# A change to a kernel

A Trainium2 kernel in raw Bass. Each change is traced through the code before it is run; then its result is given, and at the end why.

## The inputs

From the reference program:

~~~python
kernel_name = 'mk_adaln_d2_jaxref_r8_d7e0b1'
~~~

The reference program's inputs, by name, type and shape:

~~~text
L0_attn_x: float32 [1, 2048, 128]
L0_attn_W_q: float32 [128, 128]
L0_attn_W_dkv: float32 [128, 32]
L0_attn_W_uk: float32 [32, 128]
L0_attn_W_uv: float32 [32, 128]
L0_attn_W_o: float32 [128, 128]
L0_attn_ln_gamma: float32 [32]
L0_attn_ln_beta: float32 [32]
L0_ffn_Wr: float32 [8, 128]
L0_ffn_W1: float32 [8, 128, 512]
L0_ffn_W2: float32 [8, 512, 128]
L0_c: float32 [1, 128]
L0_wmod: float32 [128, 768]
L1_attn_Wq: float32 [16, 8, 8]
L1_attn_Wk: float32 [16, 8, 8]
L1_attn_Wv: float32 [16, 8, 8]
L1_attn_Wo: float32 [128, 128]
L1_ffn_gate_w: float32 [8, 128]
L1_ffn_expert_gate: float32 [8, 352, 128]
L1_ffn_expert_up: float32 [8, 352, 128]
L1_ffn_expert_down: float32 [8, 128, 352]
L1_ffn_shared_gate: float32 [352, 128]
L1_ffn_shared_up: float32 [352, 128]
L1_ffn_shared_down: float32 [128, 352]
L1_c: float32 [1, 128]
L1_wmod: float32 [128, 768]
~~~

## The kernel

This version passes the check below. Parts that the changes do not touch are left out, as marked.

~~~python
# ... lines 1 to 3 stand in the diff
from concourse.alu_op_type import AluOpType as ALU
from contextlib import ExitStack
F32 = mybir.dt.float32
BF = mybir.dt.bfloat16
U32 = mybir.dt.uint32
I32 = mybir.dt.int32
ACT = mybir.ActivationFunctionType
AX = mybir.AxisListType
P = 128
T = 2048
D = 128
H, HD = 16, 8
TILES = T // P
CH = 512
NC4 = T // CH
TPC = CH // P
LAT = 32
E8 = 8
FF0, FF1 = 512, 352
EPS = 1e-5
NEG = -1e30
SCALE = float(1 / np.sqrt(np.float32(HD)))
GH = 4
# ... lines 27 to 32 stand in the diff
C_ID, C_MN, C_MT, C_UP, C_BD, C_I8, C_IT, C_TH, C_SL, C_W = 0, 128, 256, 384, 512, 640, 648, 688, 704, 736
ROW = D + 2
PACK = [("consts", C_W), ("wq0", D), ("wdkv", LAT), ("wo0", D), ("wo1", D), ("wr0", E8), ("wr1", E8), ("w1small", 3 * HD)]
W_PACK = sum(w for _, w in PACK)
W_MOD = 2 + 12 * D
UNITS = [(0, 0), (0, 1), (0, 2), (1, 1), (0, 3), (1, 2), (1, 3), (1, 0),
         (2, 2), (2, 3), (3, 3), (2, 1), (3, 1), (2, 0), (3, 0), (3, 2)]
STEPS = [(g, Q, kb) for g, Q in UNITS for kb in range(TPC * (Q + 1))]
NU, NST = len(UNITS), len(STEPS)
UNIT = [UNITS.index(s[:2]) for s in STEPS]
FIRST = [UNIT.index(u) for u in range(NU)] + [NST]
FIRST_UNIT = [min(u for u, x in enumerate(UNITS) if x[0] == g) for g in range(NG)]
LAST = [max(s for s, x in enumerate(STEPS) if x[0] == g) for g in range(NG)]
TURN_LAG = 3
def max_tiles(g, Q):
    return [(g, Q, j, qb, c) for qb in range(TPC) for j in range(GH) for c in range(Q + 1)]
def max_width(m):
# ... lines 50 to 55 stand in the diff
        for m in max_tiles(g, Q):
            base.append(("max", m))
            if due and due[0][0] <= len(base):
                base.append(("turn", due.pop(0)[1]))
        due.append((len(base) + TURN_LAG, u))
    base += [("turn", u) for _, u in due]
    pe = dve = act = 0.0
    out, rot = [], []
    k = s = half = 0
    lat = 0.1
    ready = [1e9] * NU
    free = [0.0] * MXBUF
    last_max, exp_done = {}, [0.0, 0.0]
# ... lines 69 to 75 stand in the diff
            pe = max(pe, free[b] + lat) + (.9 if kind == "out" else .4)
            dve = max(dve, pe + lat) + {"norm": .5, "attT": .6, "out": 2.5}[kind]
            free[b] = dve
            out.append(("rot", len(rot)))
            rot.append((kind, x))
            if kind == "norm":
                Q = UNITS[x][1]
                normed[Q] += 1
                if normed[Q] == NG:
                    norms.append((dve + 4, "attT", Q))
            elif kind == "attT":
                norms.append((dve + 4, "out", x))
            continue
        t_step = max(pe, ready[UNIT[s]], exp_done[half] + lat) if s < NST and ready[UNIT[s]] < 1e8 else 1e9
        t_max = 1e9
        if k < len(base):
            kind, x = base[k]
            t_max = max(pe, free[b] + lat)
            if kind == "max":
                t_max = max(t_max, loaded[x[0]] if x[0] or x[1] < NC4 // 2 else 8.0)
            else:
                t_max = max(t_max, last_max[x] + .6)
        if t_max <= t_step + 0.2 and k < len(base):
            pe = t_max
            if kind == "max":
                w = max_width(x)
                pe += w / 2400 + .003
                dve = max(dve, pe + lat + .1) + .075 + w * .00104
                last_max[UNITS.index(x[:2])] = dve
            else:
                pe += .22
                dve = max(dve, pe + lat) + .6
                ready[x] = dve + 2.4
            free[b] = dve
            out.append(("rot", len(rot)))
            rot.append((kind, x))
            k += 1
# ... lines 113 to 137 stand in the diff
class Count:
    def __init__(self, sem):
        self.sem, self.value = sem, 0
    def next(self, n=1):
        self.value += n
        return self.value
def open_first(nc, m, dram):
    with ExitStack() as ctx:
        sb = lambda n, s, d=F32: ctx.enter_context(nc.sbuf_tensor(n, s, d))
        free_q, free_k = (t[1][:].bitcast(F32).rearrange("p j t -> p (j t)") for t in (m.QS, m.KS))
        xn, hT = free_q[:, 0:T].rearrange("p (b d) -> p b d", d=D), free_q[:, T:2 * T]
        mod, gate, sign = free_k[:, 0:W_MOD], free_k[:, W_MOD:W_MOD + 4 * D], free_k[:, W_MOD + 4 * D:W_MOD + 8 * D]
        cen, sq = (free_k[:, W_MOD + 8 * D + i * CH:W_MOD + 8 * D + (i + 1) * CH].rearrange("p (b l) -> p b l", l=LAT) for i in range(2))
        cosT, sinT = sb("cosT", [P, T]), sb("sinT", [P, T])
        scol, sbc = sb("scol", [P, 2]), sb("sbc", [P, 2, P])
        qf, res, tmp = ([sb(f"{k}{i}", [P, CH]) for i in range(2)] for k in ("qf", "res", "tmp"))
# ... lines 154 to 160 left out
        mod_loaded, pack_loaded, tables, pool_set = (m.sem(n) for n in ("mod_loaded", "pack_loaded", "tables", "pool_set"))
        x_loaded = [m.sem(f"x_loaded{c}") for c in range(NC4)]
        silu_done, bc_done, cols_ready, rows_ready, rows_out = (m.sem(n) for n in ("silu_done", "bc_done", "cols_ready", "rows_ready", "rows_out"))
        gates, modc_ready, weights_ready = Count(m.sem("gates_chain")), Count(m.sem("modc_ready")), m.sem("weights_ready")
# ... lines 165 to 170 left out
        cols = lambda c: slice(c * CH, (c + 1) * CH)
        with nc.Block() as block:
            @block.sync
            def _(sp):
# ... lines 175 to 179 left out
                for dst, key in ((cosT, "cos"), (sinT, "sin")):
                    sp.dma_start(dst[:], bass.AP(dram[key].tensor, 0, [[0, 2 * H], [T, HD // 2], [1, T]])).then_inc(tables, 16)
                sp.wait_ge(pool_set, 2)
                sp.dma_start(m.KS[0][SHIFT0:SHIFT0 + 2 * GH], dram["zo"]).then_inc(m.sem("ones_in"), 16)
                for n in (1, 3):
                    sp.wait_ge(lo_done, n + 1)
                    store(sp, m, 0, dram, 0, slice((n - 1) * CH, (n + 1) * CH), m.sem("q_stored"))
# ... lines 187 to 196 left out
            def _(pe):
                def turn(c):
# ... lines 199 to 201 left out
                    for t4 in range(TPC):
                        mm = pe.transpose(bank[1 + c % 2][:, t4 * P:(t4 + 1) * P], xn[:, c * TPC + t4], m.consts[:, C_ID:C_ID + P])
# ... lines 204 to 209 left out
                def heads(n):
                    i, c = steps[n]
                    rhs = latT[:, cols(c)] if i else hT[:, cols(c)]
                    if n == 0:
                        pe.wait_ge(weights_ready, 4)
# ... lines 215 to 225 left out
                def values(c):
                    if c:
                        pe.wait_ge(v_out, c)
                    pe.wait_ge(latT_ready, c + 1)
                    for t4 in range(TPC):
                        b = c * TPC + t4
                        mm = pe.matmul(bank[3][:, t4 * P:(t4 + 1) * P], latT[:, b * P:(b + 1) * P], m.wuv, start=True, stop=True)
                    mm.then_inc(v_ready, 1)
# ... lines 234 to 321 left out
            def _(v):
                def rope(n):
# ... lines 324 to 329 left out
                    v.tensor_tensor(tmp[0][:], product(n), cosT[:, cols(c)], ALU.mult).then_inc(chain.sem, 1)
                    v.tensor_tensor(tmp[1][:], rotated(n), sinT[:, cols(c)], ALU.mult).then_inc(proj_used, 1)
# ... lines 332 to 360 left out
                invert(1)
                chunk_in(3)
                invert(2)
                invert(3)
                v.wait_ge(pack_loaded, 32)
                for src, dst in ((m.wq, m.wqr), (m.wuk, m.wukr)):
                    w = src.rearrange("p (h u d) -> p h u d", u=2, d=HD // 2)
                    b = dst[:].rearrange("p (h u d) -> p h u d", u=2, d=HD // 2)
# ... lines 369 to 375 stand in the diff
                    v.tensor_tensor(m.w1bd[:, i].rearrange("p (h e) -> p h e", e=HD),
                                    m.consts[:, C_BD:C_BD + P].rearrange("p (h e) -> p h e", e=HD),
                                    m.w1small[:, i:i + 1, :].to_broadcast([P, H, HD]), ALU.mult).then_inc(weights_ready, 1)
                lat = bank[4].rearrange("p (b l) -> p b l", l=LAT)
                v.wait_ge(lat_ready, NC4)
                v.tensor_reduce(mean[:], lat, AX.X, ALU.add).then_inc(chain.sem, 1)
                v.wait_ge(chain.sem, chain.next())
                v.tensor_scalar(mean[:], mean[:], 1 / LAT, None, ALU.mult).then_inc(chain.sem, 1)
                v.wait_ge(chain.sem, chain.next())
                v.tensor_tensor(cen, lat, mean[:].unsqueeze(2).to_broadcast([P, TILES, LAT]), ALU.subtract).then_inc(chain.sem, 1)
                v.wait_ge(chain.sem, chain.next())
                v.tensor_tensor(sq, cen, cen, ALU.mult).then_inc(chain.sem, 1)
# ... lines 388 to 390 left out
                v.tensor_scalar(a[:], a[:], 1 / LAT, EPS, ALU.mult, ALU.add).then_inc(lat_var, 1)
# ... lines 392 to 395 left out
                v.tensor_tensor(latn[:], cen, y[:].unsqueeze(2).to_broadcast([P, TILES, LAT]), ALU.mult).then_inc(latn_ready, 1)
# ... lines 397 to 402 left out
                v.tensor_scalar(s2, g2, 0., 2., ALU.is_ge, ALU.mult).then_inc(gates.sem, 1)
# ... lines 404 to 406 left out
                v.tensor_tensor(g2, g2, s2, ALU.mult).then_inc(gates.sem, 1)
# ... lines 408 to 410 left out
                v.tensor_tensor(m.gates[:].rearrange("p a d -> p (a d)"), g2, s2, ALU.mult).then_inc(gates.sem, 1)
                v.wait_ge(gates.sem, gates.next())
                for l in range(2):
                    v.tensor_tensor(m.wo[l], m.wo[l], m.gates[:, 2 * l], ALU.mult).then_inc(weights_ready, 1)
            @block.gpsimd
            def _(g):
                for z, rows in enumerate((m.KS[0], m.QS[0])):
                    g.memset(rows[64:P].bitcast(F32), 0.).then_inc(pool_set, 1)
                    g.wait_ge(pool_set, z + 1)
                g.memset(m.VS[0][:], 0.).then_inc(pool_set, 1)
                g.wait_ge(pool_set, 3)
                g.memset(m.VS[0][:, :, :, HD:HD + 1], 1.).then_inc(pool_set, 1)
                g.wait_ge(pool_set, 4)
                for n, (i, c) in enumerate(steps):
                    g.wait_ge(mid_done, n + 1)
                    g.tensor_tensor(parts[i][:, 2, cols(c)], res[n % 2][:], parts[i][:, 1, cols(c)], ALU.subtract).then_inc(lo_done, 1)
def reciprocal_root(v, act_done, count, a, root, y, t):
# ... lines 428 to 430 left out
    v.tensor_tensor(t, y, y, ALU.mult).then_inc(count.sem, 1)
    v.wait_ge(count.sem, count.next())
    v.tensor_tensor(t, t, a, ALU.mult).then_inc(count.sem, 1)
    v.wait_ge(count.sem, count.next())
    v.tensor_scalar(t, t, -.5, 1.5, ALU.mult, ALU.add).then_inc(count.sem, 1)
    v.wait_ge(count.sem, count.next())
    v.tensor_tensor(y, y, t, ALU.mult).then_inc(count.sem, 1)
    v.wait_ge(count.sem, count.next())
class LayerNorm:
    def __init__(self, nc, ctx, m, n, xn):
        self.xn, self.taken = xn, 0
        self.roots = (0, NC4, NC4 + 1, 2 * NC4 + 1)[n]
        sb = lambda name, s: ctx.enter_context(nc.sbuf_tensor(f"{name}_ln{n}", s, F32))
        self.m, self.base = m, n * NC4
        self.st, self.mv = sb("st", [P, TILES, 6]), sb("mv", [P, TILES, 2])
# ... lines 446 to 448 left out
    def stats(self, v, c):
        m, k = self.m, self.chain
        for b in range(c * TPC, (c + 1) * TPC):
            v.bn_stats(self.st[:, b], m.x[:, b]).then_inc(k.sem, 1)
        v.wait_ge(k.sem, k.next(TPC))
        for b in range(c * TPC, (c + 1) * TPC):
            v.bn_aggr(self.mv[:, b], self.st[:, b]).then_inc(k.sem, 1)
# ... lines 456 to 458 left out
        v.wait_ge(self.var_ready, self.base + self.taken)
    def take_root(self, act, c=None):
        n, cs = (NC4, slice(0, TILES)) if c is None else (c + 1, slice(c * TPC, (c + 1) * TPC))
        act.wait_ge(self.var_ready, self.base + n)
# ... lines 463 to 467 left out
    def set_shift(self, v, c):
        cs = slice(c * TPC, (c + 1) * TPC)
        v.scalar_tensor_tensor(self.shift[:, cs], self.mv[:, cs, 0], -1., self.y[:, cs], ALU.mult, ALU.mult).then_inc(self.shift_ready, 1)
# ... lines 471 to 475 left out
    def normalise(self, v, c):
        m = self.m
        for b in range(c * TPC, (c + 1) * TPC):
            v.tensor_scalar(self.xn[:, b], m.x[:, b], self.mv[:, b, 0:1], self.y[:, b:b + 1], ALU.subtract, ALU.mult).then_inc(self.xn_ready, 1)
    def wait_chunk(self, pe, c):
        pe.wait_ge(self.xn_ready, TPC * (self.base + c + 1))
def open_second(nc, m, dram):
    with ExitStack() as ctx:
        sb = lambda name, s, d=F32: ctx.enter_context(nc.sbuf_tensor(f"{name}_pj1", s, d))
# ... lines 485 to 494 left out
        with nc.Block() as block:
# ... lines 496 to 510 left out
            def _(pe):
# ... lines 512 to 525 left out
                def values(c):
                    if c >= 2:
                        pe.wait_ge(v_out, c - 1)
                    for t4 in range(TPC):
                        b = c * TPC + t4
                        mm = pe.matmul(bank[2 + c % 2][:, t4 * P:(t4 + 1) * P], hT[:, b * P:(b + 1) * P], m.w1bd[:, 2], start=True, stop=True)
                    mm.then_inc(v_ready, 1)
# ... lines 533 to 600 left out
            def _(g):
                for n, (i, c) in enumerate(steps):
# ... lines 603 to 606 left out
def store(sp, m, L, dram, i, cols, done):
    for a in range(3):
        dst = bass.AP(dram[f"{('q_parts', 'k_parts')[i]}{L}"].tensor, a * HD * T + cols.start, [[3 * HD * T, H], [T, HD], [1, cols.stop - cols.start]])
        sp.dma_start(dst, m.parts[i][:, a, cols]).then_inc(done, 16)
def clear_shift(sp, m, dram, p, done):
    sp.dma_start(m.QS[p][SHIFT0:SHIFT0 + 2 * GH], bass.AP(dram["zrow"].tensor, 0, [[T, 2 * GH], [0, GH], [1, T]])).then_inc(done, 16)
def load_q(sp, m, L, dram, g, cols, done):
    for a in range(3):
        for b in range(3):
            r = (3 * a + b) * HD
            sp.dma_start(m.QS[g % 2][r:r + HD, :, cols], bass.AP(
                dram[f"q_parts{L}"].tensor, (g * GH * 3 + a) * HD * T + cols.start,
                [[T, HD], [3 * HD * T, GH], [1, cols.stop - cols.start]])).then_inc(done, 16)
def load_k(sp, m, L, dram, g, cols, done):
    for a in range(3):
        r = 3 * a * HD
        sp.dma_start(m.KS[g % 2][r:r + 3 * HD, :, cols], bass.AP(
            dram[f"k_parts{L}"].tensor, g * GH * 3 * HD * T + cols.start,
            [[T, 3 * HD], [3 * HD * T, GH], [1, cols.stop - cols.start]])).then_inc(done, 16)
# ... lines 626 to 633 left out
def add_rows(v, m, L, c, got):
    added = m.sem("cb_added")
    v.wait_ge(m.sem(f"rows_back{c}"), 16 * (L + 1))
    for i in range(2):
        xs = m.x[:, c * TPC:(c + 1) * TPC]
        v.tensor_tensor(xs, xs, got[:, c * TPC:(c + 1) * TPC, i], ALU.add).then_inc(added, 1)
        v.wait_ge(added, 2 * (L * NC4 + c) + i + 1)
def attention(nc, m, L, dram, weight_loads, ln):
    with ExitStack() as ctx:
# ... lines 643 to 655 stand in the diff
        weights_in = s_("weights_in")
        kq_loaded = [s_(f"kq_loaded{p}") for p in range(2)]
        v_copied = [s_(f"v_copied{p}") for p in range(2)]
        st_ready = [s_(f"st_ready{i}") for i in range(2)]
        exp_done = [s_(f"exp_done{i}") for i in range(2)]
# ... lines 661 to 667 stand in the diff
        first_count = [(Q_LOADS + K_LOADS, K_LOADS, K_LOADS)[z] + L * (Q_LOADS + K_LOADS + (z == 0)) for z in range(3)]
        first_use = [min(u for u, x in enumerate(UNITS) if x[0] == 0 and x[1] >= z) for z in range(3)]
        pool_set, ones_in = s_("pool_set"), s_("ones_in")
        with nc.Block() as block:
            @block.sync
            def _(sp):
                sp.wait_ge(s_("stored2"), 16 * STORES * (1 + 2 * L))
                if L:
                    load_q(sp, m, L, dram, 0, slice(T // 2, T), first_in[2])
                load_k(sp, m, L, dram, 0, slice(T // 2, T), first_in[2])
                loads = list(weight_loads)
                for item in ORDER:
                    if item[0] == "rot" and ROT[item[1]][0] == "turn":
                        u = ROT[item[1]][1]
                        g, Q = UNITS[u]
                        sp.wait_ge(shift_row, UB + u + 1)
                        sp.dma_start(QS[g % 2][SHIFT0:SHIFT0 + 2 * GH, :, Q * CH:(Q + 1) * CH],
                                     shrow[:, u % 4, :].unsqueeze(1).to_broadcast([2 * GH, GH, CH])).then_inc(shift_set[u % 4], 16)
                        if u == 0:
                            if L == 0:
                                sp.wait_ge(pool_set, 6)
                                sp.dma_start(KS[1][SHIFT0:SHIFT0 + 2 * GH], dram["zo"]).then_inc(ones_in, 16)
                            load_group(sp, m, L, dram, 1, kq_loaded[1])
                        elif u > 1:
                            for dst, src in loads[:2]:
                                sp.dma_start(dst, src).then_inc(weights_in, 16)
                            del loads[:2]
                    if item[0] == "av" and item[1] in LAST[:NG - 2]:
                        sp.wait_ge(av_done, 2 + SB + item[1] + 1)
                        g = LAST.index(item[1]) + 2
                        load_group(sp, m, L, dram, g, kq_loaded[g % 2])
# ... lines 699 to 719 stand in the diff
                    pe.sem_inc(av_done, 2)
                def rotate(k):
                    kind, x = ROT[k]
                    buf = mxb[k % MXBUF]
                    pe.wait_ge(mx_free, RB + k + 1)
                    if kind == "max":
                        gg, Q, j, qb, c = x
                        p, w = gg % 2, max_width(x)
                        if (qb, j, c) == (0, 0, 0):
                            u = UNITS.index((gg, Q))
                            if gg == 0:
# ... lines 731 to 733 left out
                            elif u == FIRST_UNIT[gg]:
                                pe.wait_ge(kq_loaded[p], 16 * LOADS * (L * (1 + p) + (gg + 1) // 2))
                            if L == 0 and u == FIRST_UNIT[gg] and gg < 2:
                                pe.wait_ge(ones_in, 16 * (gg + 1))
                        pe.matmul(buf[:, 0:w], QS[p][:, j, (4 * Q + qb) * P:(4 * Q + qb + 1) * P],
                                  KS[p][:, j, c * CH:c * CH + w], start=True, stop=True).then_inc(mx_ready, 1)
                    elif kind == "turn":
                        pe.wait_ge(shift_split, UB + x + 1)
                        for qb in range(TPC):
                            mm = pe.transpose(buf[:].bitcast(BF)[0:2 * GH, qb * P:(qb + 1) * P], nsh[:, x % 4, qb, :], m.identb[:])
                        mm.then_inc(mx_ready, 1)
                    elif kind == "attT":
                        pe.wait_ge(mx_free, RB + max(NORM_AT[u] for u in range(NU) if UNITS[u][1] == x) + 1 + MXBUF)
                        for qb in range(TPC):
                            mm = pe.transpose(buf[:, qb * P:(qb + 1) * P], att[:, x * TPC + qb].rearrange("p h d -> p (h d)"),
                                              m.consts[:, C_ID:C_ID + P])
                        mm.then_inc(mx_ready, 1)
                    elif kind == "out":
                        pe.wait_ge(mx_free, RB + ATTT_AT[x] + 1 + MXBUF)
                        for qb in range(TPC):
                            mm = pe.matmul(buf[:, qb * P:(qb + 1) * P], attT[:, qb * P:(qb + 1) * P], m.wo[L], start=True, stop=True)
                        mm.then_inc(mx_ready, 1)
                    else:
                        pe.wait_ge(av_free, UB + x + 1)
                        for qb in range(TPC):
                            mm = pe.transpose(buf[:, qb * P:(qb + 1) * P], avs[:, x % 2, qb * P:(qb + 1) * P], m.consts[:, C_ID:C_ID + P])
# ... lines 760 to 774 stand in the diff
                    u, p, off = UNIT[s], gg % 2, step_off(s)
                    if kb == 0:
# ... lines 777 to 786 stand in the diff
                    if item[0] == "rot":
                        rotate(item[1])
                    elif item[0] == "av":
                        values(item[1])
                    else:
                        _, s, half = item
                        if STEPS[s][2] == 0 and half == 0:
                            u = UNIT[s]
                            pe.wait_ge(shift_set[u % 4], 16 * (L * (NU // 4) + u // 4 + 1))
                        scores(s, half)
            @block.scalar
            def _(act):
                def evacuate(u):
                    act.wait_ge(av_done, 2 + SB + FIRST[u + 1])
                    if u >= 2:
                        act.wait_ge(mx_ready, RB + NORM_AT[u - 2] + 1)
# ... lines 803 to 812 stand in the diff
                evacuate(NU - 1)
            @block.vector
            def _(v):
                if L == 0:
                    v.sem_inc(mx_free, MXBUF)
                for k, (kind, x) in enumerate(ROT):
                    buf = mxb[k % MXBUF]
                    v.wait_ge(mx_ready, RB + k + 1)
                    if kind == "max":
                        g, Q, j, qb, c = x
                        u, w = UNITS.index((g, Q)), max_width(x)
                        dst = mxp[:, u % 4, qb * GH + j, c:c + 1]
                        if c < Q:
                            ins = v.tensor_reduce(dst, buf[:, 0:w], AX.X, ALU.max)
                        else:
                            ins = v.tensor_tensor_reduce(junk[:, k % MXBUF, 0:w], buf[:, 0:w], m.maskN[:, CH - w:], 1.0, -3e38,
                                                         ALU.add, ALU.max, dst)
                        ins.then_inc(mx_free, 1)
                        if (j, qb, c) == (GH - 1, TPC - 1, Q):
                            v.wait_ge(mx_free, RB + k + 1 + MXBUF)
                            v.tensor_reduce(mx[:, u % 4, :], mxp[:, u % 4, :, 0:Q + 1], AX.X, ALU.max, negate=True).then_inc(max_final, 1)
# ... lines 834 to 838 left out
                    elif kind == "turn":
                        if x >= 4:
                            v.wait_ge(shift_set[x % 4], 16 * (L * (NU // 4) + x // 4))
                        v.tensor_copy(shrow[:, x % 4, :], buf[:].bitcast(BF)[0:2 * GH, 0:CH]).then_inc(shift_row, 1)
# ... lines 843 to 846 left out
                    elif kind == "out":
                        xs = m.x[:, x * TPC:(x + 1) * TPC].rearrange("p b d -> p (b d)")
                        v.tensor_tensor(xs, xs, buf[:], ALU.add).then_inc(mx_free, 1)
                        v.wait_ge(mx_free, RB + k + 1 + MXBUF)
                        ln.stats(v, x)
                    else:
                        g, Q = UNITS[x]
                        sums = buf[:].rearrange("p (q j c) -> p q j c", j=GH, c=32)
                        v.reciprocal(rec[:, x % 2], sums[:, :, :, HD]).then_inc(rec_ready, 1)
                        v.wait_ge(rec_ready, UB + x + 1)
                        v.tensor_tensor(att[:, TPC * Q:TPC * Q + TPC, GH * g:GH * g + GH], sums[:, :, :, 0:HD],
                                        rec[:, x % 2].unsqueeze(3).to_broadcast([P, TPC, GH, HD]), ALU.mult).then_inc(mx_free, 1)
def route(nc, m, L, dram, ln):
    with ExitStack() as ctx:
        sb = lambda name, s, d=F32: ctx.enter_context(nc.sbuf_tensor(f"{name}_rt{L}", s, d))
# ... lines 862 to 869 left out
        xn = m.rows[:, 0, :, 0:D]
# ... lines 871 to 881 left out
        with nc.Block() as block:
# ... lines 883 to 901 left out
            def _(act):
# ... lines 903 to 908 left out
                if L == 0:
                    act.activation(ex[:], dif[:], ACT.Exp).then_inc(exp_out, 1)
                else:
                    act.activation(f2(val[:]), f2(val[:]), ACT.Exp).then_inc(exp_out, 1)
                for c in range(NC4):
                    ln.wait_chunk(act, c)
                    act.copy(m.rows[:, 1, c * TPC:(c + 1) * TPC, 0:D], xn[:, c * TPC:(c + 1) * TPC]).then_inc(second_copied, 1)
            @block.vector
            def _(v):
                v.tensor_copy(m.rows[:, :, :, D], C[:, C_SL:C_SL + 2 * TILES].rearrange("p (i b) -> p i b", i=2)).then_inc(m.sem("rt_slots"), 1)
# ... lines 919 to 926 left out
                if L == 1:
# ... lines 928 to 935 left out
                    v.tensor_tensor(val[:], val[:], bc(sm[:]), ALU.mult).then_inc(k.sem, 1)
                    v.wait_ge(k.sem, k.next())
                for src, top, oh in ((val, m1, oh1), (sel2, m2, oh2)):
                    v.tensor_reduce(top[:], src[:], AX.X, ALU.max).then_inc(k.sem, 1)
                    v.wait_ge(k.sem, k.next())
                    v.tensor_tensor(eq[:], src[:], bc(top[:]), ALU.is_ge).then_inc(k.sem, 1)
                    v.wait_ge(k.sem, k.next())
                    v.tensor_tensor(cand[:], eq[:], iota, ALU.mult).then_inc(k.sem, 1)
# ... lines 944 to 948 left out
                    if src is val:
                        v.scalar_tensor_tensor(f2(sel2[:]), f2(oh1[:]), NEG, f2(val[:]), ALU.mult, ALU.add).then_inc(k.sem, 1)
                        v.wait_ge(k.sem, k.next())
                v.tensor_tensor(both[:], oh1[:], oh2[:], ALU.add).then_inc(both_ready, 1)
                if L == 0:
# ... lines 954 to 957 left out
                    v.reciprocal(m.rows[:, 0, :, D + 1], sm[:]).then_inc(k.sem, 1)
                    v.wait_ge(k.sem, k.next())
                    v.tensor_tensor(m.rows[:, 1, :, D + 1], ex[:], m.rows[:, 0, :, D + 1], ALU.mult).then_inc(k.sem, 1)
                else:
# ... lines 962 to 967 left out
                    v.tensor_tensor(m.rows[:, 0, :, D + 1], m1[:], sm[:], ALU.mult).then_inc(k.sem, 1)
                    v.wait_ge(k.sem, k.next())
                    v.tensor_tensor(m.rows[:, 1, :, D + 1], m2[:], sm[:], ALU.mult).then_inc(k.sem, 1)
# ... lines 971 to 976 left out
                if L == 1:
# ... lines 978 to 987 left out
                    v.tensor_tensor(grid[:], C[:, C_IT:C_IT + 40].unsqueeze(2).to_broadcast([P, 40, E8]),
                                    texp[:, 0:E8].unsqueeze(1).to_broadcast([P, 40, E8]), ALU.is_ge).then_inc(k.sem, 1)
                    v.wait_ge(k.sem, k.next(2))
                    v.tensor_scalar(npad[:], npad[:], float(P), None, ALU.mult).then_inc(k.sem, 1)
# ... lines 992 to 1005 left out
                for i, oh in enumerate((oh1, oh2)):
                    v.tensor_tensor(cand[:], oh[:], rank[:], ALU.mult).then_inc(k.sem, 1)
# ... lines 1008 to 1016 left out
def scatter_rows(g, m, L, dram):
    pos_ready, scattered = m.sem("rt_pos"), m.sem("rt_scattered")
    for i in range(2):
# ... lines 1020 to 1022 left out
        for b in range(TILES):
            g.indirect_dma_start(out=dram[f"perm{L}"], out_offset=bass.IndirectOffsetOnAxis(ap=m.pos[:, i, b:b + 1], axis=0),
                                 in_=m.rows[:, i, b], in_offset=None).then_inc(scattered, 16)
    g.wait_ge(scattered, (L + 1) * 32 * 16)
def experts0(nc, m, dram, w1, w2):
    with ExitStack() as ctx:
        sb = lambda name, s, d=F32: ctx.enter_context(nc.sbuf_tensor(f"{name}_f0", s, d))
        rows = [sb(f"rows{i}", [P, TPC, ROW]) for i in range(4)]
# ... lines 1031 to 1034 left out
        loaded, slot_ready, stored = [m.sem(f"f0_loaded{i}") for i in range(4)], m.sem("f0_slot"), [m.sem(f"f0_stored{i}") for i in range(2)]
# ... lines 1036 to 1039 left out
        with nc.Block() as block:
            @block.sync
            def _(sp):
                for e in range(E8):
# ... lines 1044 to 1046 left out
                    sp.dma_start(rows[e % 4][:], view(dram["perm0"], e)).then_inc(loaded[e % 4], 16)
            @block.gpsimd
            def _(g):
                for e in range(E8):
                    g.wait_ge(loaded[e % 4], 16 * (e // 4 + 1))
                    if e >= 2:
                        g.wait_ge(stored[e % 2], 16 * TPC * (e // 2))
                    g.tensor_copy(slot[e % 2][:], rows[e % 4][:, :, D]).then_inc(slot_ready, 1)
# ... lines 1055 to 1062 left out
            def _(pe):
                def turn(e):
                    pe.wait_ge(loaded[e % 4], 16 * (e // 4 + 1))
# ... lines 1066 to 1101 left out
            def _(v):
                for e in range(E8):
# ... lines 1104 to 1106 left out
                    for t4 in range(TPC):
                        v.scalar_tensor_tensor(eo[e % 2][:, t4], bank[6 + e % 2][:, t4 * P:(t4 + 1) * P], rows[e % 4][:, t4, D + 1:D + 2],
                                               m.gates[:, 1], ALU.mult, ALU.mult).then_inc(eo_ready, 1)
BLOCKS1 = [(0, P), (P, P), (2 * P, FF1 - 2 * P)]
def shared_expert(nc, m, dram, gw, uw, dw):
    with ExitStack() as ctx:
        sb = lambda name, s, d=F32: ctx.enter_context(nc.sbuf_tensor(f"{name}_sh", s, d))
# ... lines 1114 to 1118 left out
        with nc.Block() as block:
# ... lines 1120 to 1153 left out
            def _(v):
                def finish(c):
                    v.wait_ge(down_ready, c + 1)
                    v.tensor_tensor(tmp[c % 2][:], bank[4 + c % 2][:].rearrange("p (b d) -> p b d", d=D),
                                    m.gates[:, 3:4, :].to_broadcast([P, TPC, D]), ALU.mult).then_inc(tmp_ready, 1)
# ... lines 1159 to 1162 left out
                for n in range(3 * NC4):
# ... lines 1164 to 1168 left out
                    v.tensor_tensor(hid[c % 2][0:w, f], bank[2 * (n % 2) + 1][0:w], sg[n % 2][0:w], ALU.mult).then_inc(hid_ready, 1)
# ... lines 1170 to 1172 left out
def experts1(nc, m, dram, gw, uw, dw):
    with ExitStack() as ctx:
        sb = lambda name, s, d=F32: ctx.enter_context(nc.sbuf_tensor(f"{name}_f1", s, d))
        rows = [sb(f"rows{i}", [P, ROW]) for i in range(4)]
# ... lines 1177 to 1183 left out
        loaded, stored = [m.sem(f"f1_loaded{i}") for i in range(4)], [m.sem(f"f1_stored{i}") for i in range(4)]
# ... lines 1185 to 1189 left out
        with nc.Block() as block:
            @block.sync
            def _(sp):
                def load(n, z, q):
                    sp.dma_start(rows[z][:], dram["perm1"][bass.ds(n * P, P)]).then_inc(loaded[z], 16)
# ... lines 1195 to 1213 left out
            def _(g):
                def meta(z, q, reused=True):
                    if reused:
                        g.wait_ge(stored[z], 16 * q)
                    g.wait_ge(loaded[z], 16 * (q + 1))
                    g.sem_inc(passed, 1)
                    g.tensor_copy(slot[z][:], rows[z][:, D:D + 1]).then_inc(slot_ready, 1)
                    g.tensor_copy(weight[z][:], rows[z][:, D + 1:D + 2]).then_inc(weight_ready, 1)
# ... lines 1222 to 1246 left out
            def _(pe):
                expert = lambda n: pe.value_load(m.tile_expert[0:1, bass.ds(n, 1)], min_val=0, max_val=E8 - 1)
                def turn(z, q):
                    pe.wait_ge(loaded[z], 16 * (q + 1))
                    pe.transpose(X[z % 2][:, 0:P], rows[z][:, 0:D], ident).then_inc(turned, 1)
# ... lines 1252 to 1318 left out
            def _(v):
                def hidden(n, z):
                    v.wait_ge(silu_done, n + 1)
                    v.tensor_tensor(hid[z % 2][:], U[z % 2][:, 0:FF1], sg[z % 2][:], ALU.mult).then_inc(hid_ready, 1)
# ... lines 1323 to 1325 left out
                def finish(n, z, q, reused=True):
# ... lines 1327 to 1330 left out
                    v.scalar_tensor_tensor(eo[z % 4][:], O[z % 2][:, 0:P], weight[z % 4][:, 0:1], m.gates[:, 3], ALU.mult, ALU.mult).then_inc(eo_ready, 1)
# ... lines 1332 to 1365 left out
class Memory:
    def __init__(self, nc, ctx):
        sb = lambda n, s, d=F32: ctx.enter_context(nc.sbuf_tensor(n, s, d))
# ... lines 1369 to 1371 left out
        self.QS = [sb(f"qs{p}", [P, GH, T], BF) for p in range(2)]
        self.KS = [sb(f"ks{p}", [P, GH, T], BF) for p in range(2)]
        self.VS = [sb(f"vs{p}", [P, TILES, GH, 32]) for p in range(2)]
        self.weights = sb("weights", [P, max(2 * E8 * FF0, (E8 + 1) * (2 * FF1 + 3 * D))])
        self.parts = [self.weights[:, 3 * i * T // 2:3 * (i + 1) * T // 2].bitcast(BF).rearrange("p (a t) -> p a t", a=3) for i in range(2)]
        self.pack, self.lpack = sb("pack_sb", [P, W_PACK]), sb("lpack_sb", [LAT, 2 * D + 2])
        at = {}
        o = 0
        for name, w in PACK:
            at[name], o = self.pack[:, o:o + w], o + w
        self.consts, self.wq, self.wdkv = at["consts"], at["wq0"], at["wdkv"]
# ... lines 1383 to 1389 stand in the diff
        self.tile_expert = sb("tile_expert", [P, 40], I32)
        self.st = [ctx.enter_context(nc.psum_tensor(f"st{i}", [P, 2, CH], F32)) for i in range(2)]
        self.mxb = [ctx.enter_context(nc.psum_tensor(f"mx{i}", [P, CH], F32)) for i in range(MXBUF)]
        self.avb = ctx.enter_context(nc.psum_tensor("av", [P, CH], F32))
        self.bank = [self.st[0][:, 0], self.st[0][:, 1], self.st[1][:, 0], self.st[1][:, 1]] + [b[:] for b in self.mxb] + [self.avb[:]]
        self.ln_chain, self.pj_chain, self.rt_chain = (Count(self.sem(n)) for n in ("ln_chain", "pj_chain", "rt_chain"))
        self.weights_total = 0
    def sem(self, name):
# ... lines 1398 to 1400 left out
def adaln_two_layers(nc, *aps):
    dram = dict(zip(INPUTS, aps))
    out = aps[-1]
    for L in range(2):
        for key in ("q_parts", "k_parts"):
            dram[f"{key}{L}"] = nc.dram_tensor(f"{key}{L}", [H * 3 * HD, T], BF).ap()
        dram[f"perm{L}"] = nc.dram_tensor(f"perm{L}", [(ROWS0, ROWS1)[L], ROW], F32).ap()
        dram[f"eo{L}"] = nc.dram_tensor(f"eo{L}", [2 * T + (0, ROWS1)[L], D], F32).ap()
    with ExitStack() as ctx:
        m = Memory(nc, ctx)
        open_first(nc, m, dram)
        for L in range(2):
            if L:
                open_second(nc, m, dram)
            with ExitStack() as wctx:
# ... lines 1416 to 1431 left out
                m.rows = wctx.enter_context(nc.sbuf_tensor(f"rows{L}", [P, 2, TILES, ROW], F32))
# ... lines 1433 to 1440 left out
def layout(i):
    a = {k: np.asarray(v) for k, v in i.items()}
    q = np.arange(P)
    consts = np.zeros((P, C_W), np.float32)
    consts[:, C_ID:C_ID + P] = np.eye(P)
    consts[:, C_MN:C_MN + P] = np.where(q[None, :] <= q[:, None], 0, NEG)
    consts[:, C_MT:C_MT + P] = np.where(q[:, None] <= q[None, :], 0, NEG)
    consts[:, C_UP:C_UP + P] = q[:, None] < q[None, :]
    consts[:, C_BD:C_BD + P] = q[:, None] // HD == q[None, :] // HD
    consts[:, C_I8:C_I8 + E8] = np.arange(E8) - E8
    consts[:, C_IT:C_IT + 40] = np.arange(40)
    consts[:, C_TH:C_TH + TILES] = P * np.arange(TILES)
    consts[:, C_SL:C_SL + 2 * TILES] = (2 * (P * np.arange(TILES)[None, None, :] + q[:, None, None]) + np.arange(2)[None, :, None]).reshape(P, -1)
    pad = np.zeros((ROWS1, ROW), np.float32)
    pad[:, D] = 2 * T + np.arange(ROWS1)
    half = HD // 2
# ... lines 1457 to 1476 left out
def kernel(**inputs):
# ... lines 1478 to 1482 left out
    for name in INPUTS:
        a = np.ascontiguousarray(laid[name])
        arrays[f"in_{name}_dram"] = a
        args.append(nc.dram_tensor(f"in_{name}_dram", a.shape, mybir.dt.from_np(a.dtype), kind="ExternalInput").ap())
    args.append(nc.dram_tensor("out_0_dram", (1, T, D), F32, kind="ExternalOutput").ap())
# ... lines 1488 to 1490 left out
~~~

## The check

Each version is built for the chip and then run in the instruction-level simulator with its race detector on. The run must end, and the outputs must be finite and agree with the reference within bounds. A version can fail by a data race, a semaphore race, a deadlock, NaN or inf, wrong values, a read of memory that it has not written, or a refusal by the build. The simulator fills memory that was never written with NaN and refuses most reads of bytes that still belong to an earlier tile.

## Change 1, to the kernel above

~~~diff
--- before.py
+++ after.py
@@ -1,3 +1,4 @@
+import itertools
 import numpy as np
 import concourse.bass as bass
 from concourse import mybir
@@ -27,6 +28,7 @@
 NG = H // GH
 SHIFT0 = 96
 MXBUF = 3
+PBUF = 3
 ROWS0 = 2 * T
 RTILES1 = 2 * T // P + E8 - 1
 ROWS1 = (RTILES1 + 1) * P
@@ -50,6 +52,8 @@
     return CH if m[4] < m[1] else (m[3] + 1) * P
 def step_off(s):
     return max(0, STEPS[s][2] * P - STEPS[s][1] * CH)
+def diagonal(s):
+    return STEPS[s][2] >= TPC * STEPS[s][1]
 def schedule():
     base, due = [], []
     for u, (g, Q) in enumerate(UNITS):
@@ -69,7 +73,20 @@
     loaded = [0.0, 22.0] + [1e9] * NG
     norms = []
     normed = [0] * NC4
-    while k < len(base) or s < NST or norms:
+    pending = []
+    def values():
+        nonlocal pe
+        x, ready_at = pending.pop(0)
+        out.append(("av", x))
+        pe = max(pe, ready_at) + 4 * (CH - step_off(x)) / 2400 + .2
+        if x in LAST:
+            loaded[LAST.index(x) + 2] = pe + 9
+        if x + 1 in FIRST:
+            norms.append((pe + 3, "norm", UNIT[x]))
+    while k < len(base) or s < NST or norms or pending:
+        if pending and (pending[0][1] <= pe or s == NST):
+            values()
+            continue
         b = len(rot) % MXBUF
         if norms and norms[0][0] <= pe or (k == len(base) and s == NST):
             _, kind, x = norms.pop(0)
@@ -113,25 +130,19 @@
         else:
             pe = t_step
             w = CH - step_off(s)
-            pe += 2 * w / 2400 + (.11 if STEPS[s][2] >= TPC * STEPS[s][1] else 0)
+            pe += 2 * w / 2400
             act = max(act, pe + lat + .1) + .19 + 2 * w * .000833
             exp_done[half] = act
             out.append(("scores", s, half))
+            if half == 0 and len(pending) == 2:
+                values()
             if half == 1:
-                if s:
-                    out.append(("av", s - 1))
-                    pe += 4 * (CH - step_off(s - 1)) / 2400
-                    if s - 1 in LAST:
-                        loaded[LAST.index(s - 1) + 2] = pe + 9
-                    if s in FIRST:
-                        norms.append((pe + 3, "norm", UNIT[s] - 1))
+                pending.append((s, act + lat + (.8 if diagonal(s) else 0)))
                 s += 1
-                if s == NST:
-                    out.append(("av", NST - 1))
-                    norms.append((pe + 3, "norm", NU - 1))
             half ^= 1
     return out, rot, pe
 ORDER, ROT, _ = schedule()
+DIAGONALS = list(itertools.accumulate(int(diagonal(s)) for s in range(NST)))
 NROT = len(ROT)
 ATTT_AT = {x: k for k, (kind, x) in enumerate(ROT) if kind == "attT"}
 NORM_AT = {x: k for k, (kind, x) in enumerate(ROT) if kind == "norm"}
@@ -369,7 +380,7 @@
                     v.tensor_scalar(b[:, :, 0], w[:, :, 1], -1., None, ALU.mult).then_inc(weights_ready, 1)
                     v.tensor_copy(b[:, :, 1], w[:, :, 0]).then_inc(weights_ready, 1)
                 v.tensor_copy(m.identb[:], m.consts[:, C_ID:C_ID + P]).then_inc(weights_ready, 1)
-                v.tensor_copy(m.maskTb[:], m.consts[:, C_MT:C_MT + P]).then_inc(weights_ready, 1)
+                v.tensor_scalar(m.capT[:], m.consts[:, C_MT:C_MT + P], 0., 3e38, ALU.is_ge, ALU.mult).then_inc(weights_ready, 1)
                 v.memset(m.maskN[:, 0:CH - P], 0.).then_inc(weights_ready, 1)
                 v.tensor_copy(m.maskN[:, CH - P:], m.consts[:, C_MN:C_MN + P]).then_inc(weights_ready, 1)
                 for i in range(3):
@@ -643,13 +654,13 @@
         sb = lambda name, s, d=F32: ctx.enter_context(nc.sbuf_tensor(f"{name}_at{L}", s, d))
         QS, KS = m.QS, m.KS
         VS = m.VS
-        probs = sb("probs", [P, 2, GH, CH])
+        probs = sb("probs", [P, PBUF, GH, CH])
         avs = sb("avs", [P, 2, CH])
         mxp = sb("mxp", [P, 4, GH * TPC, NC4])
         mx = sb("mx", [P, 4, GH * TPC])
         nsh = sb("nsh", [P, 4, TPC, 2 * GH], BF)
         shrow = sb("shrow", [2 * GH, 4, CH], BF)
-        junk = sb("junk", [P, MXBUF, CH])
+        junk = sb("junk", [P, MXBUF, CH], BF)
         att, attT, rec = sb("att", [P, TILES, H, HD]), sb("attT", [P, CH]), sb("rec", [P, 2, TPC, GH])
         st, mxb, avb = m.st, m.mxb, m.avb
         s_ = m.sem
@@ -661,7 +672,8 @@
         shift_set = [s_(f"shift_set{u}") for u in range(4)]
         (av_done, av_free, max_final, hi_split, mx_ready, mx_free, shift_split, shift_row) = (s_(n) for n in (
             "av_done", "av_free", "max_final", "hi_split", "mx_ready", "mx_free", "shift_split", "shift_row"))
-        rec_ready = s_("rec_ready")
+        rec_ready, masked = s_("rec_ready"), s_("masked")
+        MB = L * DIAGONALS[-1]
         RB, SB, UB = L * NROT, L * NST, L * NU
         GB = L * NG // 2
         first_in = [s_(f"first_in{z}") for z in range(3)]
@@ -699,21 +711,32 @@
                 sp.wait_ge(weights_in, 16 * m.weights_total)
             @block.gpsimd
             def _(g):
-                for gg in range(NG):
-                    p, i = gg % 2, gg // 2
-                    if L == 0 and gg == 1:
-                        for z, rows in enumerate((KS[1], QS[1])):
-                            g.memset(rows[64:P].bitcast(F32), 0.).then_inc(pool_set, 1)
-                            g.wait_ge(pool_set, 5 + z)
-                        g.memset(VS[1][:], 0.).then_inc(pool_set, 1)
-                        g.wait_ge(pool_set, 7)
-                        g.memset(VS[1][:, :, :, HD:HD + 1], 1.).then_inc(pool_set, 1)
-                        g.wait_ge(pool_set, 8)
-                    if i:
+                def copy_values(gg):
+                    p = gg % 2
+                    if gg >= 2:
                         g.wait_ge(av_done, 2 + SB + LAST[gg - 2] + 1)
                     g.tensor_copy(VS[p][:, :, :, 0:HD], m.vall[:, :, gg * GH * HD:(gg + 1) * GH * HD].rearrange(
                         "p b (h d) -> p b h d", d=HD)).then_inc(v_copied[p], 1)
-                    g.wait_ge(v_copied[p], GB + i + 1)
+                    g.wait_ge(v_copied[p], GB + gg // 2 + 1)
+                copy_values(0)
+                if L == 0:
+                    for z, rows in enumerate((KS[1], QS[1])):
+                        g.memset(rows[64:P].bitcast(F32), 0.).then_inc(pool_set, 1)
+                        g.wait_ge(pool_set, 5 + z)
+                    g.memset(VS[1][:], 0.).then_inc(pool_set, 1)
+                    g.wait_ge(pool_set, 7)
+                    g.memset(VS[1][:, :, :, HD:HD + 1], 1.).then_inc(pool_set, 1)
+                    g.wait_ge(pool_set, 8)
+                copy_values(1)
+                for s in range(NST):
+                    if diagonal(s):
+                        here = probs[:, s % PBUF, :, step_off(s):step_off(s) + P]
+                        for half in range(2):
+                            g.wait_ge(exp_done[half], SB + s + 1)
+                        g.affine_select(here, here, [[0, GH], [1, P]], ALU.is_ge, 0.0, 0, -1).then_inc(masked, 1)
+                        g.wait_ge(masked, MB + DIAGONALS[s])
+                    if s in LAST[:NG - 2]:
+                        copy_values(LAST.index(s) + 2)
             @block.tensor
             def _(pe):
                 if L == 0:
@@ -760,15 +783,13 @@
                         mm.then_inc(mx_ready, 1)
                 def scores(s, half):
                     gg, Q, kb = STEPS[s]
-                    p, off, diag = gg % 2, step_off(s), kb >= TPC * Q
+                    p, off = gg % 2, step_off(s)
                     if s:
                         pe.wait_ge(exp_done[half], SB + s)
                     for y in range(2):
                         j = 2 * half + y
                         mm = pe.matmul(st[half][:, y, off:CH], KS[p][:, j, kb * P:(kb + 1) * P], QS[p][:, j, Q * CH + off:(Q + 1) * CH],
-                                       start=True, stop=True, skip_group_check=diag)
-                        if diag:
-                            mm = pe.matmul(st[half][:, y, off:off + P], m.identb[:], m.maskTb[:], start=False, stop=True, skip_group_check=True)
+                                       start=True, stop=True)
                     mm.then_inc(st_ready[half], 1)
                 def values(s):
                     gg, Q, kb = STEPS[s]
@@ -777,10 +798,12 @@
                         pe.wait_ge(v_copied[p], GB + gg // 2 + 1)
                         if u:
                             pe.wait_ge(av_free, UB + u)
+                    if diagonal(s):
+                        pe.wait_ge(masked, MB + DIAGONALS[s])
                     for half in range(2):
                         pe.wait_ge(exp_done[half], SB + s + 1)
                     for j in range(GH):
-                        mm = pe.matmul(avb[32 * j:32 * j + 32, off:CH], VS[p][:, kb, j, :], probs[:, s % 2, j, off:CH],
+                        mm = pe.matmul(avb[32 * j:32 * j + 32, off:CH], VS[p][:, kb, j, :], probs[:, s % PBUF, j, off:CH],
                                        start=kb == 0, stop=kb == TPC * Q + 3, tile_position=(0, 32 * j), skip_group_check=True)
                     mm.then_inc(av_done, 1)
                 for item in ORDER:
@@ -803,10 +826,11 @@
                     act.copy(avs[:, u % 2, :], avb[:]).then_inc(av_free, 1)
                 for s, (g, Q, kb) in enumerate(STEPS):
                     off = step_off(s)
-                    act.wait_ge(av_done, SB + s + 1)
+                    if SB + s >= PBUF:
+                        act.wait_ge(av_done, 2 + SB + s - PBUF + 1)
                     for half in range(2):
                         act.wait_ge(st_ready[half], SB + s + 1)
-                        act.activation(probs[:, s % 2, 2 * half:2 * half + 2, off:CH], st[half][:, :, off:CH], ACT.Exp,
+                        act.activation(probs[:, s % PBUF, 2 * half:2 * half + 2, off:CH], st[half][:, :, off:CH], ACT.Exp,
                                        scale=SCALE).then_inc(exp_done[half], 1)
                     if kb == 0 and s:
                         evacuate(UNIT[s] - 1)
@@ -1383,7 +1407,7 @@
         self.wo, self.wr = [at["wo0"], at["wo1"]], [at["wr0"], at["wr1"]]
         self.w1small = at["w1small"].rearrange("p (i e) -> p i e", e=HD)
         self.wuk, self.wuv, self.lngb = self.lpack[:, 0:D], self.lpack[:, D:2 * D], self.lpack[:, 2 * D:2 * D + 2]
-        self.identb, self.maskTb, self.maskN = sb("identb", [P, P], BF), sb("maskTb", [P, P], BF), sb("maskN", [P, CH])
+        self.identb, self.capT, self.maskN = sb("identb", [P, P], BF), sb("capT", [P, P]), sb("maskN", [P, CH])
         self.wqr, self.wukr, self.w1bd = sb("wqr", [P, D]), sb("wukr", [LAT, D]), sb("w1bd", [P, 3, D])
         self.modc, self.gates = sb("modc", [P, 8]), sb("gates", [P, 4, D])
         self.pos = sb("pos", [P, 2, TILES], U32)
~~~

### Trace

1. The diff in order.
 - `itertools` import; `PBUF = 3`; `diagonal(s)`.
 - `schedule()`: `("av", x)` items move to a `pending` list emitted by `values()`, and norms are queued from there. `DIAGONALS` is a running count.
 - Setup: `maskTb` (BF) becomes `capT` (F32), by `tensor_scalar` `is_ge, mult`.
 - Attention tiles: `probs` 2 to 3 slots; `junk` F32 to BF; semaphore `masked`; base `MB`.
 - GpSimd: `copy_values`, and an `affine_select` per diagonal step.
 - PE: mask matmul gone from `scores`; wait on `masked` in `values`; slots `s % PBUF`.
 - ACT: new `av_done` wait; slots `s % PBUF`.

2. Mask geometry. The `here` block is `[P, GH, P]` at `off:off+P`; partition is key, innermost index is query. Pattern `[[0, GH],[1, P]]`, base 0, multiplier -1 gives q - p >= 0 kept, else 0.0. For step (0,0,kb=2), off = 256 and keys and queries both start at 256, so the triangle is right. Columns below off are not read by `probs[..., off:CH]`. Operands are SBUF, legal for GpSimd.

3. Do scores without the mask overflow? The shift now bounds only the causal entries, so exp of a future key can exceed 1. An fp32 overflow needs a scaled excess above about 88; these are 8-wide dot products of projected normalised rows. The input scales are not printed, and nothing shown makes 88 likely. The select then writes 0.0 in those places.

4. Order of the select. `g.wait_ge(exp_done[half], SB + s + 1)` for both halves precedes it, and PE waits `masked` at `MB + DIAGONALS[s]`. For unit 0, s = 0..3 gives 1..4; at L = 1, `MB` is the last value of layer 0. Only GpSimd increments it. Closed.

5. Slot reuse in `probs`. ACT at s = 3, L = 0 waits `av_done` >= 2+0+3-3+1 = 3: the seed of 2 plus av(0). At s = 4 it waits 4, hence av(1). For s < 3 the slots are fresh. At L = 1, s = 0 waits SB, already met after layer 0. av(s-3) completing implies its mask ran, as PE waited for it. Closed.

6. Space and dtype. `probs` grows by 4*512*4 = 8192 B per partition, `junk` shrinks by 3*512*2 = 3072 B, `capT` adds 256 B net: 5376 B more. The whole total cannot be formed from the printed lines. `junk` is only the discarded elementwise output; the max goes to F32 `dst`. `capT` has a writer and no printed reader; the `weights_ready` count is unchanged.

7. GpSimd queue. `copy_values(0)`, memsets with `pool_set` 5 to 8, `copy_values(1)`, then the step loop. At s in `LAST[:2]` it masks s and then waits av_done for s. That av needs only the mask just made. No cycle there.

8. PE order against `probs` slots. av(s-2) is emitted at the latest after scores(s, 0). Exp s needs av(s-3), which is emitted no later than after scores(s-1, 0). No cycle in the steady state.

9. PE order against ACT's `evacuate`. ACT runs, for s = 4 (the first step of unit 1): wait `st_ready[half]`, two activations, then `if kb == 0 and s: evacuate(UNIT[s] - 1)`. So `av_free` for unit 0 is raised only after both halves of scores(4) have been issued and exponentiated. PE's norm item does `pe.wait_ge(av_free, UB + x + 1)`. Question: can ("rot", norm 0) stand before scores(4, 0) in `ORDER`?

10. In the removed code, `out.append(("av", s - 1))` stood under `if half == 1`, and norms of a unit were queued there, so norm 0 always followed scores(4, 1). The new `values()` runs whenever `pending[0][1] <= pe`, independent of step 4, and appends norm 0 at `pe + 3`. The old guarantee is gone; only simulated time decides.

11. Times by hand for the start. Unit 0 has 16 max tiles: vector cost .208, .341, .474, .607 us, four each, about 6.5 us. Turn 0 is due after three unit 1 tiles, so it comes near 8 us, and `ready[0]` = dve + 2.4, near 11 us. Steps 0..3 have widths 512, 384, 256, 128: ACT cost .38 + 4*w*.000833 each, about 5.8 us in all, near 2 us a step once PE work for av and max tiles is added. av(3) then is ready at about 18 to 20 us (with the .8 for the diagonal), and norm 0 becomes due about 3 us later, 21 to 23 us.

12. Step 4 meanwhile needs `ready[1]`, which is 1e9 until turn 1 is emitted; then `t_step` is 1e9 and the scheduler can take only base tiles. Turn 1 comes after the other 29 unit 1 tiles (16 of about .61 and 16 of about .41 us in the whole unit) and three unit 2 tiles: about 16 us after turn 0, near 24 to 25 us, with `ready[1]` near 27 to 28. While it takes max tiles, `pe` keeps advancing with the vector's `free[b]`, so `norms[0][0] <= pe` becomes true first and norm 0 is emitted ahead of scores(4, 0). The margin is around 4 us or more.

13. On the machine: PE reaches `rotate` for norm 0 and waits `av_free` >= 1. ACT has done exp 0..3 and waits `st_ready[0]` >= 5 for s = 4. The PE instructions that would raise it sit behind the norm; the Trainium skill's TensorE page has matmuls start and complete in program order, only weight loads being pulled ahead. Vector waits for the `mx_ready` of a later tile, GpSimd for exp 4. Every queue stops. Even where unit 0 escaped, every other unit boundary with a late turn poses the same hazard.

14. Weighing. The mask, slot rotation and counters close. The cycle between `av_free` and `st_ready` is fixed by the static `ORDER`, hence certain on every run if the hand timing holds, and it has a margin. Overflow and space remain small doubts. The forecast is a hang in layer 0's attention, at the norm of unit 0.

Verdict before the run: it deadlocks (chance of passing: 13 in 100).

### Result

The version produced NaN or inf.

~~~text
NonfiniteError: dt.float32@st0_set:[[1024, 128], [1, 1024]]_acted has 9 nonfinite elements, 0.006866455078125%
~~~

## Trying a fix

The message reports 9 nonfinite values in the ScalarE result from `st0`: 9 of 128*1024 is 0.006866 percent, so a full-width `ACT.Exp`. Change 1 removed the `maskTb` matmul from `scores`, while the row maximum still uses `maskN`. Future keys are therefore unbounded by the shift, and exp can reach inf before `affine_select` runs. Unmasking the maximum instead would underflow permitted keys; putting NEG on the future keys' scores before exp avoids both. The printed diagonal matmul supplies it; `capT` has no printed reader. Separately, steps 9 to 13 find that ORDER can put norm u before the scores of unit u+1, while ACT evacuates u only after those scores. ACT must follow ORDER, evacuating at each unit's last `av`. Merely moving evacuation ahead of the next exp could block on an `av` queued behind later scores.

~~~diff
--- before.py
+++ after.py
@@ -381,5 +381,5 @@
                     v.tensor_copy(b[:, :, 1], w[:, :, 0]).then_inc(weights_ready, 1)
                 v.tensor_copy(m.identb[:], m.consts[:, C_ID:C_ID + P]).then_inc(weights_ready, 1)
-                v.tensor_scalar(m.capT[:], m.consts[:, C_MT:C_MT + P], 0., 3e38, ALU.is_ge, ALU.mult).then_inc(weights_ready, 1)
+                v.tensor_copy(m.maskTb[:], m.consts[:, C_MT:C_MT + P]).then_inc(weights_ready, 1)
                 v.memset(m.maskN[:, 0:CH - P], 0.).then_inc(weights_ready, 1)
                 v.tensor_copy(m.maskN[:, CH - P:], m.consts[:, C_MN:C_MN + P]).then_inc(weights_ready, 1)
@@ -790,5 +790,7 @@
                         j = 2 * half + y
                         mm = pe.matmul(st[half][:, y, off:CH], KS[p][:, j, kb * P:(kb + 1) * P], QS[p][:, j, Q * CH + off:(Q + 1) * CH],
-                                       start=True, stop=True)
+                                       start=True, stop=True, skip_group_check=diagonal(s))
+                        if diagonal(s):
+                            mm = pe.matmul(st[half][:, y, off:off + P], m.identb[:], m.maskTb[:], start=False, stop=True, skip_group_check=True)
                     mm.then_inc(st_ready[half], 1)
                 def values(s):
@@ -825,15 +827,15 @@
                         act.wait_ge(mx_ready, RB + NORM_AT[u - 2] + 1)
                     act.copy(avs[:, u % 2, :], avb[:]).then_inc(av_free, 1)
-                for s, (g, Q, kb) in enumerate(STEPS):
-                    off = step_off(s)
-                    if SB + s >= PBUF:
-                        act.wait_ge(av_done, 2 + SB + s - PBUF + 1)
-                    for half in range(2):
+                for item in ORDER:
+                    if item[0] == "av" and item[1] + 1 in FIRST:
+                        evacuate(UNIT[item[1]])
+                    elif item[0] == "scores":
+                        _, s, half = item
+                        off = step_off(s)
+                        if half == 0 and SB + s >= PBUF:
+                            act.wait_ge(av_done, 2 + SB + s - PBUF + 1)
                         act.wait_ge(st_ready[half], SB + s + 1)
                         act.activation(probs[:, s % PBUF, 2 * half:2 * half + 2, off:CH], st[half][:, :, off:CH], ACT.Exp,
                                        scale=SCALE).then_inc(exp_done[half], 1)
-                    if kb == 0 and s:
-                        evacuate(UNIT[s] - 1)
-                evacuate(NU - 1)
             @block.vector
             def _(v):
@@ -1408,5 +1410,5 @@
         self.w1small = at["w1small"].rearrange("p (i e) -> p i e", e=HD)
         self.wuk, self.wuv, self.lngb = self.lpack[:, 0:D], self.lpack[:, D:2 * D], self.lpack[:, 2 * D:2 * D + 2]
-        self.identb, self.capT, self.maskN = sb("identb", [P, P], BF), sb("capT", [P, P]), sb("maskN", [P, CH])
+        self.identb, self.maskTb, self.maskN = sb("identb", [P, P], BF), sb("maskTb", [P, P], BF), sb("maskN", [P, CH])
         self.wqr, self.wukr, self.w1bd = sb("wqr", [P, D]), sb("wukr", [LAT, D]), sb("w1bd", [P, 3, D])
         self.modc, self.gates = sb("modc", [P, 8]), sb("gates", [P, 4, D])
~~~

Future keys reach exp near -1e30 and give zero, so the overflow ends, while three slots and the Pool select remain. ACT now waits only on PE items earlier in ORDER, and `FIRST` holds NST, so the last unit is evacuated too. Counts are unchanged and `maskTb` needs 256 bytes per partition less than `capT`. The remaining risks are the unproved select and a semaphore race; they weigh less than the two cured faults. Chance of passing: 77 in 100.

The patched version passed the check.

The pass confirms that masking before the exp removes the overflow; the patched version was not run on a chip. The patch cures, but gives up taking the mask off the PE and leaves the Pool select redundant. The ACT reorder was not tested alone. "ACT now waits only on PE items earlier in ORDER" is not guaranteed: `evacuate(u)` also waits for `NORM_AT[u - 2]`, placed by simulated time. `schedule()` still omits the .11 for the mask matmul.

## Why change 1 failed

The deciding rule comes from the check, as its message applies it: each activation must give a finite result, even where a later write would replace it. Before the change, the `m.maskTb` matmul with `start=False` put about -1e30 on future keys ahead of `ACT.Exp`, so the causal-only shift bounded every entry that could be large.

On a chip (not run) the infs lie inside the `here` block, and PE waits on `masked`, so a select that writes 0.0 by index would remove them before any matmul reads them. The code points to a checker objection only; this is inferred, since the run stopped at the activation.

The trace in hindsight. Step 3 asked the right question and closed it with "nothing shown makes 88 likely", a magnitude assumed from "normalised rows" though no input scale is printed. The printed code gave the warning: the shift covers causal keys only, and `m.capT` holds 0 at future keys and 3e38 elsewhere, which looks like a clamp meant for results after the exp, though step 6 noted that it has no printed reader. The printed check fails a version for NaN or inf without limiting this to the outputs, so the later 0.0 could not close the question.

Steps 9 to 13 inferred a hang from hand timing of `schedule()`. The loss of order is real in the code, but no run shows whether `ORDER` puts norm 0 before `scores(4, 0)`: the first stopped at the inf, and the patched version changed the ACT order together with the mask. Step 13's own account has exps 0 to 3 finished before that stop, so an inf there would come first; step 14 called the hang certain if the hand timing holds, and left overflow a small doubt, without weighing this. Step 13 also has GpSimd waiting for exp 4, but step 4 is `(0, 1, 0)`, which is not diagonal; once the selects of unit 0 are done, its next wait is for exp 8.

To carry over. When a causal mask moves from before an exp to after it, check whether the subtracted maximum still bounds the entries now exposed; a later overwrite does not help if every intermediate must be finite.
